# A change to a kernel

A Trainium2 kernel in raw Bass. Each change is traced through the code before it is run; then its result is given, and at the end why.

## The inputs

From the reference program:

~~~python
kernel_name = 'mk_perceiver_d2_seqx_r4_42bd12'
~~~

The reference program's inputs, by name, type and shape:

~~~text
x: float32 [1, 128, 256]
ctx_1024: float32 [1, 12544, 256]
mask_SxS_bc0: bool [128, 128]
L0_xattn_Wq: float32 [256, 256]
L0_xattn_Wk: float32 [256, 256]
L0_xattn_Wv: float32 [256, 256]
L0_xattn_hist_W: float32 [256, 512]
L0_xattn_hist_b: float32 [512]
L0_xattn_hist_ln_g: float32 [512]
L0_xattn_hist_ln_b: float32 [512]
L0_xattn_ctx_W1: float32 [512, 128]
L0_xattn_ctx_b1: float32 [128]
L0_xattn_ctx_W2: float32 [128, 1]
L0_xattn_ctx_b2: float32 [1]
L0_xattn_kg_W1: float32 [512, 256]
L0_xattn_kg_b1: float32 [256]
L0_xattn_kg_ln_g: float32 [256]
L0_xattn_kg_ln_b: float32 [256]
L0_xattn_kg_W2: float32 [256, 144]
L0_xattn_kg_b2: float32 [144]
L0_xattn_proj_W: float32 [256, 256]
L0_xattn_proj_b: float32 [256]
L0_attn_Wh: float32 [256, 256]
L0_attn_bh: float32 [256]
L0_attn_Wq: float32 [256, 256]
L0_attn_bq: float32 [256]
L0_attn_Wk: float32 [256, 256]
L0_attn_bk: float32 [256]
L0_attn_Wv: float32 [256, 256]
L0_attn_bv: float32 [256]
L0_attn_beta: float32 [256]
L0_attn_ln_w: float32 [256]
L0_attn_ln_b: float32 [256]
L0_attn_Wo: float32 [256, 256]
L0_attn_bo: float32 [256]
L0_ffn_Wg: float32 [16, 256]
L0_ffn_We_gate: float32 [16, 128, 256]
L0_ffn_We_up: float32 [16, 128, 256]
L0_ffn_We_down: float32 [16, 256, 128]
L0_ffn_Ws_gate: float32 [512, 256]
L0_ffn_Ws_up: float32 [512, 256]
L0_ffn_Ws_down: float32 [256, 512]
L0_ffn_Wsg: float32 [1, 256]
L1_xattn_Wq: float32 [256, 256]
L1_xattn_bq: float32 [256]
L1_xattn_Wo: float32 [256, 256]
L1_xattn_bo: float32 [256]
L1_attn_w_qkvff: float32 [1280, 256]
L1_attn_w_gated: float32 [256, 256]
L1_attn_b_gated: float32 [256]
L1_attn_w_proj: float32 [256, 256]
L1_attn_b_proj: float32 [256]
L1_attn_gn_w: float32 [256]
L1_attn_gn_b: float32 [256]
L1_attn_w_ff: float32 [256, 512]
L1_attn_rms_w: float32 [256]
L1_ffn_U1: float32 [256, 64]
L1_ffn_V1: float32 [64, 1024]
L1_ffn_b1: float32 [1024]
L1_ffn_U2: float32 [1024, 64]
L1_ffn_V2: float32 [64, 256]
L1_ffn_b2: float32 [256]
~~~

## The kernel

This version passes the check below. Parts that the changes do not touch are left out, as marked.

~~~python
from contextlib import ExitStack
import numpy as np
import concourse.bass as bass
from concourse import mybir
F32 = mybir.dt.float32
F32R = mybir.dt.float32r
U8 = mybir.dt.uint8
U32 = mybir.dt.uint32
ALU = mybir.AluOpType
ACT = mybir.ActivationFunctionType
AX_X = mybir.AxisListType.X
P = 128
T = 128
D = 256
KD = D // P
H = 16
HD = D // H
S = 12544
# ... lines 19 to 21 left out
CH = 256
# ... lines 23 to 28 left out
GW = GC * CH
GROUPS = [(8 * g, 8 * g + 8) for g in range(5)] + [(40, 44), (44, 48), (48, 49)]
NGR = len(GROUPS)
STEADY = 5
FRONT_SLOT = 12
# ... lines 34 to 40 stand in the diff
VW = HD + 1
TILES = S // P
UT = 4
UK = UT * P
EU = -(-TILES // UT)
EXPS = NG * EU
# ... lines 47 to 49 left out
LEAD = 3
# ... lines 51 to 57 left out
E = 16
ER = 4
FH = 1024
class Steps:
    def __init__(self, sem, names):
        self.sem, self.names, self.at = sem, names.split(), 0
    def done(self, ins, name):
        assert self.names[self.at] == name, (self.names[self.at], name)
        self.at += 1
        ins.then_inc(self.sem, 1)
    def wait(self, eng, name):
        eng.wait_ge(self.sem, self.names.index(name) + 1)
def wait_at(eng, sem, value):
    if isinstance(value, int) and value <= 0:
        return
    eng.wait_ge(sem, value)
# ... lines 74 to 89 left out
def step_plan():
    steps, placed, turned = [], EU + LEAD, 1
# ... lines 92 to 100 left out
def pack_columns(parts):
    at, out = 0, {}
    for name, width in parts:
        out[name] = (at, width)
        at += width
# ... lines 106 to 127 stand in the diff
    ("iota", E)])
HIST_COLS, N_HIST = pack_columns([
    ("W1", CT * P), ("W2", 1), ("b", CT), ("g", CT), ("beta", CT), ("b1", 1), ("b2", 1)])
L0_COLS, N_L0 = pack_columns([
    ("x_q", KD * D), ("x_k", KD * D), ("x_v", KD * D), ("x_proj", KD * D), ("kg1", CT * D), ("kg2", KD * H * 9),
    ("a_kvh", KD * 3 * D), ("a_q", KD * D), ("a_o", KD * D), ("gates", KD * (E + 1)), ("a_bq", KD),
    ("kg_g", D), ("kg_b", D), ("beta", D), ("ln_w", D), ("ln_b", D)])
L0_ROWS, N_ROWS0 = pack_columns([("kg_b1", D), ("kg_b2", H * 9), ("proj_b", D), ("a_kvh", 3 * D), ("a_bo", D)])
# ... lines 136 to 142 left out
FFN_PIECE = N_FFN // FFN_PIECES
# ... lines 144 to 150 left out
def constants():
    out = np.zeros((P, N_CONST), np.float32)
    def put(name, values):
        at, width = CONST_COLS[name]
# ... lines 155 to 161 left out
    for q in range(4):
        for hh in range(2):
            for d in range(HD):
                src = 32 * q + HD * hh + d
# ... lines 166 to 172 left out
def tables():
# ... lines 174 to 177 left out
    scale = (scale_vec[None, :] ** power[:, None]).astype(f)
# ... lines 179 to 190 left out
def build_kernel(nc, k_scratch, v_scratch, ones_scratch, ctx_t, x_in, mask_in, const_in, hist_in, l0_in, rows0_in, xw_in, x_bo_in, x_o_in, l1_in, rows1_in, v_in,
                 tables_in, out):
    with ExitStack() as outer:
        def sem(name):
            return outer.enter_context(nc.semaphore(name))
        def sb(name, shape, dt=F32, scope=outer):
            return scope.enter_context(nc.sbuf_tensor(name, shape, dt))
        bank = outer.enter_context(nc.psum_tensor("bank", [P, 8, 512], F32))
        const = sb("const", [P, N_CONST])
        x = sb("x", [P, D])
        xn = sb("xn", [P, D])
        xT = sb("xT", [P, KD, T])
# ... lines 203 to 206 left out
        mv = sb("mv", [P, 2])
        var_eps = sb("var_eps", [P, 1])
        rstd = sb("rstd", [P, 1])
        x_wts = sb("x_wts", [P, N_XW])
        def part(tile, cols, name, k=None):
            at, width = cols[name]
            view = tile[:, at:at + width]
            return view if k is None else view.rearrange("p (k n) -> p k n", k=k)
        ident = part(const, CONST_COLS, "ident")
        same_head = part(const, CONST_COLS, "same_head")
        head_col = same_head.rearrange("p (h d) -> p h d", d=HD)[:, :, 0]
        iota = part(const, CONST_COLS, "iota")
        ab = ExitStack()
        w0 = sb("w_l0", [P, N_L0], scope=ab)
# ... lines 221 to 229 left out
        cap = sb("cap", [P, T], scope=ab)
# ... lines 231 to 269 left out
        rows0 = sb("rows0", [1, N_ROWS0], scope=ab)
        lb = ExitStack()
        gone = sb("gone", [P, 1], scope=lb)
        q_blocks = sb("q_blocks", [P, KD, 8, T], scope=lb)
        kT = sb("kT", [P, KD, T], scope=lb)
        v0 = sb("v0", [P, D], scope=lb)
# ... lines 276 to 281 stand in the diff
        kern = sb("kern", [P, H, 9], scope=lb)
        kern_m = sb("kern_m", [P, H], scope=lb)
        s_max = sb("s_max", [P, H], scope=lb)
        s_sum = sb("s_sum", [P, H], scope=lb)
        o0 = sb("o0", [P, D], scope=lb)
        oT = sb("oT", [P, KD, T], scope=lb)
        lb.close()
        lc = ExitStack()
        k_sig = sb("k_sig", [P, D], scope=lc)
        v_lin = sb("v_lin", [P, D], scope=lc)
# ... lines 292 to 299 stand in the diff
        ld = ExitStack()
        e_gate = sb("e_gate", [P, E], scope=ld)
        e_log = sb("e_log", [P, E + 1], scope=ld)
        top8 = sb("top8", [P, 8], scope=ld)
        top_at = sb("top_at", [P, 8], U32, scope=ld)
# ... lines 305 to 315 left out
        q_f = sb("q_f", [P, KD, T], scope=le)
        q_h = sb("q_h", [P, KD, T], F32R, scope=le)
        q_l = sb("q_l", [P, KD, T], scope=le)
        q_max = sb("q_max", [P, NG, T], F32R, scope=le)
        q_stack = sb("q_stack", [P, NG, T], F32R, scope=le)
# ... lines 321 to 325 left out
        o1 = sb("o1", [P, D], scope=le)
        o1T = sb("o1T", [HD, H * T], scope=le)
# ... lines 328 to 346 left out
        xr = sb("xr", [P, D], scope=lf)
        xrT = sb("xrT", [P, KD, T], scope=lf)
        rot = sb("rot", [P, 3, 2 * D], scope=lf)
        qkT = sb("qkT", [P, 4, T], scope=lf)
        k_blocks = sb("k_blocks", [P, KD, 8, T], scope=lf)
        v1 = sb("v1", [P, D], scope=lf)
        scoreT = sb("scoreT", [P, H, T], scope=lf)
        ffT = sb("ffT", [P, CT, T], scope=lf)
# ... lines 355 to 357 left out
        gate1 = sb("gate1", [P, D], scope=lf)
        yT = sb("yT", [P, KD, T], scope=lf)
        pT = sb("pT", [64, T], scope=lf)
        hT = sb("hT", [P, FH // P, T], scope=lf)
# ... lines 362 to 366 left out
        ld_const, ld_hist, ld_small = sem("ld_const"), sem("ld_hist"), sem("ld_small")
        ld_l0, ld_mask, ld_l1 = sem("ld_l0"), sem("ld_mask"), sem("ld_l1")
        ld_xw, ld_xo, ld_ffn = sem("ld_xw"), sem("ld_xo"), sem("ld_ffn")
        stored = sem("stored")
        dve_own, act_own, pool_own = sem("dve_own"), sem("act_own"), sem("pool_own")
        pe_s = Steps(sem("pe_steps"), PE_STEPS)
        dve_s = Steps(sem("dve_steps"), DVE_STEPS)
        act_s = Steps(sem("act_steps"), ACT_STEPS)
        pool_s = Steps(sem("pool_steps"), POOL_STEPS)
        h_loaded = [sem("h_loaded0"), sem("h_loaded1")]
        h_high, h_low, h_proj, h_sq = sem("h_high"), sem("h_low"), sem("h_proj"), sem("h_sq")
        h_add2, h_add1, h_ms, h_ve, h_rs = sem("h_add2"), sem("h_add1"), sem("h_ms"), sem("h_ve"), sem("h_rs")
        h_bc, h_rw, h_nm, h_eh = sem("h_bc"), sem("h_rw"), sem("h_nm"), sem("h_eh")
        h_w1, h_hid, h_w2, h_lg = sem("h_w1"), sem("h_hid"), sem("h_w2"), sem("h_lg")
        h_gm, h_p, h_ws = sem("h_gm"), sem("h_p"), sem("h_ws")
# ... lines 382 to 385 left out
        def pairs_of(group):
            lo, hi = GROUPS[group]
            return range(lo // 2, -(-hi // 2))
        def pieces_of(group):
            lo, hi = GROUPS[group]
# ... lines 391 to 398 left out
        c_kp, c_kf, c_kh, c_kl = sem("c_kp"), sem("c_kf"), sem("c_kh"), sem("c_kl")
        c_vt, c_vc = sem("c_vt"), sem("c_vc")
        k_stored = [sem("k_stored0"), sem("k_stored1")]
        v_stored = [sem("v_stored0"), sem("v_stored1")]
        c_stack = [[sem(f"c_stack{b}{c}") for c in range(CHUNKS)] for b in range(2)]
        c_vals = [sem("c_vals0"), sem("c_vals1")]
        c_max, c_red, c_hm, c_nt = sem("c_max"), sem("c_red"), sem("c_hm"), sem("c_nt")
# ... lines 406 to 411 stand in the diff
        turn_at[0] = exp_ring.take()
        for exps, turns in step_plan():
            for e in exps:
                exp_at[e] = exp_ring.take()
            for s in turns:
# ... lines 417 to 419 left out
        def _(sp):
            sp.dma_start(const[:, :], const_in).then_inc(ld_const, 16)
# ... lines 422 to 438 left out
            for n in range(NCH + 8):
# ... lines 440 to 447 left out
                if n == 7:
# ... lines 449 to 451 left out
                    pool_s.wait(sp, "v_ones")
                    sp.dma_start(ones_scratch.rearrange("a (p k) -> (a p) k", k=TILES), ones_tile[:, :]).then_inc(c_ones, 16)
                if n % 6 == 5 and n // 6 - 1 in range(L0_PIECES):
                    lo = (n // 6 - 1) * L0_PIECE
                    hi = min(lo + L0_PIECE, N_L0)
                    sp.dma_start(w0[:, lo:hi], l0_in[:, lo:hi]).then_inc(ld_l0, 16)
            store_values(VG - 1)
            dve_s.wait(sp, "history_done")
            sp.dma_start(rows0[:, :], rows0_in).then_inc(ld_rows0, 16)
            for n in range(FFN_PIECES):
                lo = n * FFN_PIECE
                sp.dma_start(wf[:, lo:lo + FFN_PIECE],
                             l0_in[:, N_L0 + lo:N_L0 + lo + FFN_PIECE]).then_inc(ld_ffn, 16)
            def load_keys(s, c):
                cols = slice(c * CHUNK, (c + 1) * CHUNK)
                if s >= 2:
                    sp.wait_ge(c_sc, exp_at[EU * (s - 2) + ((c + 1) * CHUNK - 1) // UK][0] + 1)
                for at, which in ((0, 0), (HD, 1), (2 * HD + 1, 0)):
                    for hh in range(2):
                        row = 2 * HD * s + HD * hh
                        sp.dma_start(k_stack[s % 2][64 * hh + at:64 * hh + at + HD, cols].bitcast(F32),
                                     k_scratch[which, row:row + HD, cols]).then_inc(c_stack[s % 2][c], 16)
            def load_values(s):
                if s >= 2:
                    sp.wait_ge(c_wt, EU * (s - 1))
# ... lines 477 to 482 left out
            dve_s.wait(sp, "x1")
# ... lines 484 to 497 left out
            sp.wait_ge(c_sc, exp_at[EU * (NG - 1) - 1][0] + 1)
            sp.dma_start(x_o[:, :, :], x_o_in.rearrange("(k d) n -> d k n", d=HD)).then_inc(ld_xo, 16)
# ... lines 500 to 508 left out
        def _(pe):
            def product(out_ap, pairs):
                for n, (lhs, rhs) in enumerate(pairs):
                    last = nc.tensor.matmul(out_ap, lhs, rhs, start=(n == 0), stop=(n == len(pairs) - 1))
                return last
# ... lines 514 to 536 left out
            def spread_rstd(n):
                pe.wait_ge(h_rs, n + 1)
                wait_at(pe, h_rw, n)
                for s in range(2):
                    last = nc.tensor.matmul(bank[:, 4, s * HB:(s + 1) * HB], h_rstd[:, s:s + 1].broadcast_to([P, P]),
                                            ident, start=True, stop=True)
# ... lines 543 to 611 left out
            def bias(rows, cols, name, lo=0, width=None):
                at, n = cols[name]
                width = n if width is None else width
                return (ones_row[0:1, :], rows[0:1, at + lo:at + lo + width])
# ... lines 616 to 618 left out
            act_s.wait(pe, "xT1")
# ... lines 620 to 630 left out
            act_s.wait(pe, "kT0")
# ... lines 632 to 636 left out
            act_s.wait(pe, "kg_h")
# ... lines 638 to 640 left out
            dve_s.wait(pe, "kg_hT")
            pe_s.done(product(bank[:, 0, 0:H * 9], [(kg_hT[:, k], kg2[:, k]) for k in range(KD)]
                              + [bias(rows_kg, L0_ROWS, "kg_b2")]), "kg2")
            act_s.wait(pe, "v0")
            for n, name in ((0, "shift_down"), (1, "shift_up")):
                for b in range(4):
                    dve_s.wait(pe, f"att0_{b}")
                    if n == 1:
                        act_s.wait(pe, f"down0_{b}")
# ... lines 650 to 668 stand in the diff
            pe_s.done(product(bank[:, 1, 0:D], [(oT[:, k], wo[:, k]) for k in range(KD)]
                              + [bias(rows0, L0_ROWS, "proj_b")]), "proj0")
# ... lines 671 to 685 stand in the diff
                                 start=True, stop=True)
            for m in range(KD):
# ... lines 688 to 697 stand in the diff
            pe_s.done(product(bank[:, 2, 0:D], [(gT[:, k], ao[:, k]) for k in range(KD)]
                              + [bias(rows0, L0_ROWS, "a_bo")]), "proj1")
            turn("xn3", xn, "xn3_t")
            dve_s.wait(pe, "xT3")
            wg = part(w0, L0_COLS, "gates", KD)
            pe_s.done(product(bank[:, 1, 0:E + 1], [(xT[:, k], wg[:, k]) for k in range(KD)]), "gates")
# ... lines 704 to 733 left out
            contract(ROUNDS - 1)
            turn("xn4", xn, "xn4_t")
            dve_s.wait(pe, "xT4")
            xw = part(x_wts, XW_COLS, "x_w", KD)
            for m in range(KD):
# ... lines 739 to 750 stand in the diff
                wait_at(pe, c_red, max_freed(m))
                if u == 0 and s < 2:
                    pe.wait_ge(c_fill[s], 32)
                lo, hi = u * UK, min(u * UK + UK, S)
                if u == 0 or (hi - 1) // CHUNK > (lo - 1) // CHUNK:
                    pe.wait_ge(c_stack[s % 2][(hi - 1) // CHUNK], 96 * (s // 2 + 1))
                for hh, at in enumerate(max_banks(m)):
                    last = nc.tensor.matmul(bank[:, at, 0:hi - lo], q_max[head_rows[hh], s, :],
                                            k_stack[s % 2][head_rows[hh], lo:hi], start=True, stop=True)
                last.then_inc(c_max, 1)
# ... lines 761 to 781 left out
            def weigh(e):
# ... lines 783 to 787 left out
                for t, k in enumerate(unit_tiles(u)):
                    for hh in range(2):
                        at = 32 * (2 * hh + k % 2)
                        last = nc.tensor.matmul(bank[at:at + 32, SUM_BANK, 0:T],
                                                vals[:, s % 2, hh, k * VW:k * VW + 32],
# ... lines 793 to 800 stand in the diff
            for exps, turns in step_plan():
                ahead = [m for m in range(exps[0] + EU + LEAD, exps[-1] + EU + LEAD + 1) if m < EXPS]
                for m in ahead[0:1]:
                    maximum(m)
                for e in exps:
# ... lines 806 to 824 left out
            dve_s.wait(pe, "o1")
# ... lines 826 to 829 left out
            dve_s.wait(pe, "o1T")
# ... lines 831 to 835 left out
            dve_s.wait(pe, "xT5")
            qkv, ff, gated, wp = (part(w1, L1_COLS, n, KD) for n in ("qkv", "ff", "gated", "proj"))
            wff = part(w1, L1_COLS, "w_ff", CT)
            dve_s.wait(pe, "xr")
# ... lines 840 to 844 left out
            dve_s.wait(pe, "xrT")
# ... lines 846 to 851 left out
            dve_s.wait(pe, "rot")
# ... lines 853 to 855 left out
            dve_s.wait(pe, "k_blocks5")
            for h in range(H):
                if h == 0:
                    act_s.wait(pe, "ffT")
# ... lines 860 to 884 left out
            act_s.wait(pe, "hT")
# ... lines 886 to 889 left out
        def _(act):
            own = [0]
            def link(ins):
                own[0] += 1
                ins.then_inc(act_own, 1)
                act.wait_ge(act_own, own[0])
            A = nc.scalar.activation
# ... lines 897 to 910 left out
            def features(i, c):
# ... lines 912 to 915 left out
                A(eh[:, group % 2, c, at:at + width], normed[:, i % 2, c, 0:width], ACT.Gelu,
                  bias=v_hist["beta"][:, c:c + 1], scale=v_hist["g"][:, c:c + 1]).then_inc(h_eh, 1)
            def squares(n, half):
# ... lines 919 to 921 left out
                for c in (2 * half, 2 * half + 1):
                    ins = A(square[:, c, :], bank[:, 2 * (n % 2) + half, (c % 2) * CH:(c % 2 + 1) * CH], ACT.Square,
                            bias=b_centered[:, c:c + 1])
                ins.then_inc(h_sq, 1)
            def widen(n):
                act.wait_ge(h_bc, n + 1)
                wait_at(act, h_nm, CT * n)
                A(rstd_wide[:, :], bank[:, 4, 0:CH], ACT.Copy).then_inc(h_rw, 1)
            def weights(group):
                lo, hi = GROUPS[group]
                gb, cols = lo // GC % 2, slice(lo % GC * CH, (lo % GC + hi - lo) * CH)
                act.wait_ge(h_gm, group + 1)
                A(logits[:, gb, cols], logits[:, gb, cols], ACT.Exp,
                  bias=group_stats[:, group, MAX_COL:MAX_COL + 1],
                  accum_out=group_stats[:, group, SUM_AT:SUM_AT + 1]).then_inc(h_p, 1)
            def keys_full(n):
# ... lines 938 to 940 left out
                for m in range(KD):
                    ins = A(k_full[:, n % 2, m, :], bank[:, 7, m * CH:(m + 1) * CH], ACT.Identity, bias=xb[:, m:m + 1])
                ins.then_inc(c_kf, 1)
            def values_copy(n):
# ... lines 945 to 948 left out
                if n == 0:
                    pool_s.wait(act, "v_ones")
                A(vst[:, group % 2, :, at:at + 2, 0:HD].rearrange("p h t d -> p t h d"),
                  bank[:, 7, :].rearrange("p (t h d) -> p t h d", t=2, h=H), ACT.Copy).then_inc(c_vc, 1)
# ... lines 953 to 1002 left out
            dve_s.wait(act, "kg_n")
            act_s.done(A(kg_h[:, :], kg_n[:, :], ACT.Gelu), "kg_h")
            dve_s.wait(act, "kern_shift")
            act_s.done(A(kern[:, :, :], kern[:, :, :], ACT.Exp), "kern_e")
            for n, name in ((0, "shift_down"), (1, "shift_up")):
                for b in range(4):
                    pe_s.wait(act, f"{name}{b}")
# ... lines 1010 to 1025 stand in the diff
            act_s.done(A(e_gate[:, :], e_log[:, 0:E], ACT.Exp, bias=g_neg[:, :]), "e_gate")
            act_s.done(A(s_gate[:, :], e_log[:, E:E + 1], ACT.Exp, scale=-1.0), "s_gate_e")
            for r in range(E // ER + 1):
                pe_s.wait(act, f"expand{r}")
                if r >= 2:
# ... lines 1031 to 1041 stand in the diff
                ins.then_inc(c_exp, 1)
            def exponentials(e):
                n, at = exp_at[e]
                width = T * len(unit_tiles(e % EU))
                act.wait_ge(c_sc, n + 1)
                wait_at(act, c_wt, e - NPB + 1)
                A(prob[:, e % NPB, :, 0:width], bank[:, at:at + 2, 0:width], ACT.Exp).then_inc(c_exp, 1)
            def sums_copy(s):
                act.wait_ge(c_wt, EU * (s + 1))
                A(o_part[:, s, :], bank[:, SUM_BANK, 0:T], ACT.Copy).then_inc(c_ev, 1)
# ... lines 1052 to 1065 left out
            pe_s.wait(act, "ff5")
            act.wait_ge(ld_l1, 64)
            dve_s.wait(act, "xrT")
# ... lines 1069 to 1072 left out
            for c in range(FH // P):
                ins = A(hT[:, c, :], bank[:, 2 + c // 4, (c % 4) * T:(c % 4 + 1) * T], ACT.Gelu_apprx_tanh,
                        bias=b1[:, c:c + 1])
            act_s.done(ins, "hT")
        @block.gpsimd
        def _(pool):
# ... lines 1079 to 1082 left out
            pool_s.wait(pool, "half_power")
            pool.wait_ge(ld_const, 16)
            dve_s.wait(pool, "hist_weights")
            nc.gpsimd.memset(vst[:, :, :, :, HD:VW], 1.0).then_inc(pool_own, 1)
            pool_s.done(nc.gpsimd.memset(ones_tile[:, :], 1.0), "v_ones")
            def low_part(n, b):
                pool.wait_ge(h_high, n + 1)
                wait_at(pool, h_ws, n - 2 * GC)
                TT(hc_low[:, b], hc_raw[:, b], hc_high[:, b].bitcast(F32), ALU.subtract).then_inc(h_low, 1)
            def deviation(n):
                pool.wait_ge(h_ve, n + 1)
                wait_at(pool, h_bc, n)
                TT(h_rstd[:, :], h_var[:, :], half_power[:, 0:1].broadcast_to([P, 2]), ALU.pow).then_inc(h_rs, 1)
# ... lines 1096 to 1116 left out
        def _(dve):
            V = nc.vector
            own = [0]
            def link(ins):
                own[0] += 1
                ins.then_inc(dve_own, 1)
                dve.wait_ge(dve_own, own[0])
            def done(ins, name):
                dve_s.done(ins, name)
                dve_s.wait(dve, name)
            V.memset(ones_row[:, :], 1.0).then_inc(dve_own, 1)
            V.memset(ones[:, :], 1.0).then_inc(dve_own, 1)
            V.memset(group_stats[:, :, :], 0.0).then_inc(dve_own, 1)
# ... lines 1130 to 1164 left out
            def normalise(n, half):
                b, at = n % 2, n % 2 * CH
                dve.wait_ge(h_rw, n + 1)
                for c in (2 * half, 2 * half + 1):
                    wait_at(dve, h_eh, CT * (n // 2 - 2) + c + 1)
                    V.scalar_tensor_tensor(out=normed[:, n // 2 % 2, c, at:at + CH],
                                           in0=bank[:, 2 * b + half, (c % 2) * CH:(c % 2 + 1) * CH],
                                           scalar=b_centered[:, c:c + 1], in1=rstd_wide[:, :],
                                           op0=ALU.add, op1=ALU.mult).then_inc(h_nm, 1)
            def logit(i):
# ... lines 1175 to 1180 left out
                V.tensor_scalar(logits[:, gb, at:at + width], bank[:, 6, 0:width], v_hist["b2"], None, ALU.add,
                                ALU.max, accum_out=pair_max[:, gb, i % GP:i % GP + 1]).then_inc(h_lg, 1)
                if i == pairs_of(group)[-1]:
                    dve.wait_ge(h_lg, i + 1)
                    V.tensor_reduce(group_stats[:, group, MAX_COL:MAX_COL + 1],
                                    pair_max[:, gb, pairs_of(group)[0] % GP:i % GP + 1], AX_X,
                                    ALU.max, negate=True).then_inc(h_gm, 1)
            def weighted_sum(group, half, c, lo, width):
                gb = GROUPS[group][0] // GC % 2
                dve.wait_ge(h_p, group + 1)
                part_of = eh[:, gb, c, lo:lo + width]
# ... lines 1192 to 1200 left out
            def spread_x(name):
# ... lines 1202 to 1206 left out
                else:
                    pool_s.wait(dve, "rstd1")
# ... lines 1209 to 1254 left out
            act_s.wait(dve, "g_w")
# ... lines 1256 to 1263 left out
            link(V.tensor_reduce(cc[:, :], g_cc[:, :, :].rearrange("p g (h c) -> p c (g h)", c=CT), AX_X, ALU.add))
            link(V.tensor_scalar(cc[:, :], cc[:, :], g_one[:, :], None, ALU.mult))
            done(V.tensor_copy(cc_wide[:, :, :], cc[:, :].unsqueeze(2).broadcast_to([P, CT, P])), "cc_wide")
            for b in range(2):
                dve.wait_ge(k_stored[b], 32 * ((NCH + 1 - b) // 2))
# ... lines 1269 to 1282 stand in the diff
            def turned(b):
                return bank[:, b, 0:D].rearrange("p (k t) -> p k t", k=KD)
            dve.wait_ge(ld_const, 16)
            def head_blocks(out, b, m, name=None):
                ins = V.tensor_tensor(out[:, m], b.unsqueeze(1).broadcast_to([P, 8, T]),
                                      head_col.unsqueeze(2).broadcast_to([P, 8, T]), ALU.mult)
                link(ins) if name is None else done(ins, name)
            def att_rows(b):
                pe_s.wait(dve, f"scores0_{b}")
                done(V.scalar_tensor_tensor(out=att[:, 1, 4 * b:4 * b + 4, 1:T + 1],
                                            in0=bank[:, 4 + b, :].rearrange("p (h t) -> p h t", t=T), scalar=HD ** -0.5,
                                            in1=keep[:, :].unsqueeze(1).broadcast_to([P, 4, T]),
                                            op0=ALU.mult, op1=ALU.mult), f"att0_{b}")
            pe_s.wait(dve, "qkv0")
# ... lines 1297 to 1306 stand in the diff
            att_rows(1)
            pe_s.wait(dve, "kg_t")
            done(V.tensor_copy(kg_hT[:, :, :], turned(0)), "kg_hT")
            att_rows(2)
            att_rows(3)
            pe_s.wait(dve, "kg2")
            kp = bank[:, 0, 0:H * 9].rearrange("p (h n) -> p h n", n=9)
            link(V.tensor_reduce(kern_m[:, :], kp, AX_X, ALU.max))
            done(V.tensor_tensor(kern[:, :, :], kp, kern_m[:, :].unsqueeze(2).broadcast_to([P, H, 9]), ALU.subtract),
                 "kern_shift")
            act_s.wait(dve, "kern_e")
            link(V.tensor_reduce(kern_m[:, :], kern[:, :, :], AX_X, ALU.add))
# ... lines 1319 to 1354 stand in the diff
            spread = lambda a: a.unsqueeze(2).broadcast_to([P, H, HD])
            done(V.tensor_tensor(heads(o0[:, :]), heads(bank[:, 7, 0:D]), spread(s_sum[:, :]), ALU.mult), "o0")
            pe_s.wait(dve, "o0_t")
            done(V.tensor_copy(oT[:, :, :], turned(0)), "o0T")
# ... lines 1359 to 1381 stand in the diff
            done(V.scalar_tensor_tensor(out=x[:, :], in0=bank[:, 2, 0:D], scalar=0.0, in1=x[:, :], op0=ALU.max,
                                        op1=ALU.add), "x2")
            norm_turn(3)
            pe_s.wait(dve, "gates")
            link(V.tensor_copy(e_log[:, :], bank[:, 1, 0:E + 1]))
# ... lines 1387 to 1393 left out
            act_s.wait(dve, "s_gate_e")
# ... lines 1395 to 1400 left out
            def hidden_units(r):
                act_s.wait(dve, f"silu{r}")
# ... lines 1403 to 1406 left out
            def mix(r):
                pe_s.wait(dve, f"contract{r}")
                last = r == E // ER
                for n in range(1 if last else ER):
                    w = s_gate[:, :] if last else score[:, r * ER + n:r * ER + n + 1]
                    ins = V.scalar_tensor_tensor(out=x[:, :], in0=bank[:, 6 + n // 2, (n % 2) * D:(n % 2 + 1) * D],
# ... lines 1413 to 1424 left out
            norm_turn(4)
            xb = part(x_wts, XW_COLS, "x_b")
            link(V.memset(neg_max[:, :, :].bitcast(F32), 0.0))
            link(V.memset(vals[:, :, :, TILES * VW:], 0.0))
            pe_s.wait(dve, "q4")
# ... lines 1430 to 1443 stand in the diff
                if u == 0:
                    wait_at(dve, c_hm, s - 1)
                dve.wait_ge(c_max, m + 1)
                at = max_banks(m)
                if s == 0:
                    V.tensor_reduce(unit_max[:, 0, u, :], bank[:, at[0]:at[0] + 2, 0:width], AX_X, ALU.max,
                                    negate=True).then_inc(c_red, 2)
                else:
                    for hh in range(2):
                        V.tensor_reduce(unit_max[:, s % 2, u, hh:hh + 1], bank[:, at[hh], 0:width], AX_X, ALU.max,
                                        negate=True).then_inc(c_red, 1)
# ... lines 1455 to 1468 left out
            done(V.tensor_tensor(heads(o1[:, :]), flat_acc[:, :, 0:HD], spread(o_den[:, :]), ALU.mult), "o1")
            pe_s.wait(dve, "o1_t")
            done(V.tensor_copy(o1T[:, :].rearrange("p (b t) -> p b t", b=4), bank[0:HD, 0:4, :]), "o1T")
            pe_s.wait(dve, "proj4")
            done(V.tensor_tensor(x[:, :], x[:, :], bank[:, 1, 0:D], ALU.add), "x5")
# ... lines 1474 to 1476 left out
            pool_s.wait(dve, "rms5")
# ... lines 1478 to 1482 left out
            pe_s.wait(dve, "xr_t")
            done(V.tensor_copy(xrT[:, :, :], turned(1)), "xrT")
            pe_s.wait(dve, "qkv5")
# ... lines 1486 to 1490 left out
            done(V.tensor_tensor(rot[:, 0, :], rot[:, 1, :], rot[:, 2, :], ALU.add), "rot")
            pe_s.wait(dve, "rot_t")
# ... lines 1493 to 1509 left out
            pool_s.wait(dve, "gn_rstd")
# ... lines 1511 to 1513 left out
            act_s.wait(dve, "gate1")
# ... lines 1515 to 1527 left out
def kernel(**inputs):
# ... lines 1529 to 1539 left out
    X, A, F = "L0_xattn_", "L0_attn_", "L0_ffn_"
# ... lines 1541 to 1543 left out
    kvh = np.concatenate([a[A + n][:, by_head] for n in ("Wk", "Wv", "Wh")], 1)
# ... lines 1545 to 1550 left out
    rows0 = np.concatenate([a[X + "kg_b1"], a[X + "kg_b2"], a[X + "proj_b"]]
# ... lines 1552 to 1580 left out
~~~

## The check

Each version is built for the chip and then run in the instruction-level simulator with its race detector on. The run must end, and the outputs must be finite and agree with the reference within bounds. A version can fail by a data race, a semaphore race, a deadlock, NaN or inf, wrong values, a read of memory that it has not written, or a refusal by the build. The simulator fills memory that was never written with NaN and refuses most reads of bytes that still belong to an earlier tile. The race detector takes semaphore waits and drains, with what follows from them, as order. Queue order serves between TensorE's matmuls and transposes, except in the row-tile case below; on another engine it does not order a compute instruction's write after an earlier compute instruction's read, whatever the distance. It also counts as data races, when nothing orders them, two engines on one PSUM bank and 32-partition quadrant, reads included; two matmuls from different row tiles of one tiling mode into one bank and quadrant; and two Pool instructions in which different Q7 cores both read or both write the same 16 partitions, the cores being counted from each operand's start partition. A wait on an engine's compute instruction covers its earlier compute instructions. Most reads of SBUF or PSUM bytes last written under another tensor's name are refused, padding included.

## Change 1, to the kernel above

~~~diff
--- before.py
+++ after.py
@@ -34,7 +34,9 @@
 C2 = 512
 CT = C2 // P
 SUM_AT, MAX_COL, N_STAT = 2 * CT, 2 * CT + 1, 2 * CT + 2
-QH = 4
+HEAD_SETS = ((0, 4), (11, 14), (4, 8), (14, 16), (8, 11))
+SUM_SETS = {1: 5, 3: 6}
+NTAP = 6
 TAPS = (3, 4, 5, 0, 1, 2, 6, 7, 8)
 ROW_TOKENS = D // HD
 NG = H // 2
@@ -106,22 +108,23 @@
     return out, at
 PE_STEPS = """
 bias_mean xn1_t qkv0 kg1 scores0_0 scores0_1 scores0_2 scores0_3 kg_t kg2 shift_down0 shift_down1 shift_down2
-shift_down3 shift_up0 shift_up1 shift_up2 shift_up3 prob_t0 prob_t1 prob_t2 prob_t3 pv0 o0_t proj0 xn2_t qkvh1
+shift_down3 shift_up0 shift_up1 shift_up2 shift_up3 prob_t0 prob_t1 prob_t2 prob_t3 prob_t4 pv0 o0_t proj0 xn2_t
+kv_lin qkvh1
 kv1 num_den gated1_t proj1 xn3_t gates expand0 expand1 contract0 expand2 contract1 expand3 contract2 expand4
-contract3 contract4 xn4_t q4 q4_stack o1_t proj4 xn5_t xr_t gated5 qkv5 ff5 rot_t scores5_0 scores5_1 scores5_2
+contract3 contract4 xn4_t q4 q4_stack0 q4_stack1 q4_stack2 q4_stack3 o1_t proj4 xn5_t xr_t gated5 qkv5 ff5 rot_t scores5_0 scores5_1 scores5_2
 scores5_3 y5 y5_t proj5 xn6_t p6 h6 q6 out6"""
 ACT_STEPS = """
 g_w xT1 kT0 v0 kg_h kern_e
-down0_0 down0_1 down0_2 down0_3 up0_0 up0_1 up0_2 up0_3 prob0_0 prob0_1 prob0_2 prob0_3 kq1
-e_gate s_gate_e silu0 silu1 silu2 silu3 silu4 ffT gate1 hT"""
+down0_0 down0_1 down0_2 down0_3 up0_0 up0_1 up0_2 up0_3 prob0_0 prob0_1 prob0_2 prob0_3 prob0_4 k_sig
+kq1 e_gate s_gate_e silu0 silu1 silu2 silu3 silu4 q_stack ffT gate1 hT"""
 POOL_STEPS = """
 half_power v_ones rstd1 rstd_kg rstd2 rstd_att rstd3 rstd4 rstd5 rms5 gn_rstd rstd6"""
 DVE_STEPS = """
 hist_constants hist_weights x_parts mask var1 xn1 g_shift cc_wide history_done q_blocks0 var_kg kg_n att0_0 att0_1
-kg_hT att0_2 att0_3 kern_shift kernels s_max0 s_max1 probT0 s_max2 probT1 s_max3
-probT2 probT3 o0 o0T x1 var2 xn2 xT2 v1
+kg_hT att0_2 att0_3 kern_shift kernels s_max0 s_max2 s_max1 probT0 s_max3 probT1
+probT2 s_max4 probT3 probT4 o0 o0T x1 var2 xn2 xT2 v1
 kv_blocks var_att gated1 gT x2 var3 xn3 xT3 g_neg hid0 hid1 mixed0 hid2 mixed1 hid3 mixed2 hid4 mixed3 x3 var4
-xn4 xT4 q4_parts q_max q_stack o1 o1T x5 var5 xn5 xT5 ss5 xr xrT rot k_blocks5 scoreT0 scoreT1 scoreT2
+xn4 xT4 q4_high q4_parts q_max0 o1 o1T x5 var5 xn5 xT5 ss5 xr xrT rot k_blocks5 scoreT0 scoreT1 scoreT2
 scoreT3 gn_var y5n yT x5b var6 xn6 xT6 pT qT2 x6"""
 CONST_COLS, N_CONST = pack_columns([
     ("ident", P), ("same_head", P), ("shift_down", P), ("shift_up", P), ("sel_high", 4 * P), ("sel_low", 4 * P),
@@ -276,6 +279,7 @@
         att = sb("att", [P, 3, H, T + 2], scope=lb)
         conv = sb("conv", [P, H, T], scope=lb)
         probT = sb("probT", [P, H, T], scope=lb)
+        tap_part = sb("tap_part", [P, NTAP, T], scope=lb)
         kg_n = sb("kg_n", [P, D], scope=lb)
         kg_h = sb("kg_h", [P, D], scope=lb)
         kg_hT = sb("kg_hT", [P, KD, P], scope=lb)
@@ -292,8 +296,10 @@
         h_beta = sb("h_beta", [P, D], scope=lc)
         q_sig = sb("q_sig", [P, KD, T], scope=lc)
         kv = sb("kv", [P, KD, P], scope=lc)
-        k_sum = sb("k_sum", [P, KD, P], scope=lc)
-        den = sb("den", [P, D], scope=lc)
+        k_sum = sb("k_sum", [P, KD, 8], scope=lc)
+        den = sb("den", [P, H], scope=lc)
+        gain1 = sb("gain1", [P, D], scope=lc)
+        shift1 = sb("shift1", [P, D], scope=lc)
         att1 = sb("att1", [P, D], scope=lc)
         gT = sb("gT", [P, KD, T], scope=lc)
         lc.close()
@@ -406,6 +412,7 @@
         c_sc, c_exp, c_wt = sem("c_sc"), sem("c_exp"), sem("c_wt")
         c_ev, c_ot, c_fill, ld_rows0 = sem("c_ev"), sem("c_ot"), [sem("c_fill0"), sem("c_fill1")], sem("ld_rows0")
         ld_kg = sem("ld_kg")
+        c_tap, c_acc = sem("c_tap"), sem("c_acc")
         c_ones = sem("c_ones")
         exp_ring = Ring(EXP_BANKS)
         exp_at, turn_at = {}, {}
@@ -650,19 +657,42 @@
                     pe_s.done(nc.tensor.matmul(bank[:, 1 + b, :], part(const, CONST_COLS, name),
                                                att[:, 1, 4 * b:4 * b + 4, 1:T + 1], start=True, stop=True),
                               f"{name}{b}")
+            tap_at = [0]
+            def sum_taps(b):
+                lo, hi = HEAD_SETS[b]
+                for h in range(lo, hi):
+                    for tap in TAPS:
+                        n = tap_at[0]
+                        tap_at[0] += 1
+                        pe.wait_ge(c_tap, n + 1)
+                        nc.tensor.matmul(bank[:, SUM_SETS[b], (h - lo) * T:(h - lo + 1) * T], ident,
+                                         tap_part[:, n % NTAP, :], start=(tap == TAPS[0]),
+                                         stop=(tap == TAPS[-1])).then_inc(c_acc, 1)
+            def turn_probs(b):
+                lo, hi = HEAD_SETS[b]
+                act_s.wait(pe, f"prob0_{b}")
+                for h in range(lo, hi):
+                    last = nc.tensor.transpose(bank[:, b, (h - lo) * T:(h - lo + 1) * T], conv[:, h, :], ident)
+                pe_s.done(last, f"prob_t{b}")
+            def values0(b):
+                dve_s.wait(pe, f"probT{b}")
+                for h in range(*HEAD_SETS[b]):
+                    last = nc.tensor.matmul(bank[:, 7, h * HD:(h + 1) * HD], probT[:, h, :], v0[:, h * HD:(h + 1) * HD],
+                                            start=True, stop=True)
+                return last
+            sum_taps(1)
+            turn_probs(0)
+            sum_taps(3)
             pe.wait_ge(ld_rows0, 16)
-            for h in range(H):
-                if h % 4 == 0:
-                    act_s.wait(pe, f"prob0_{h // 4}")
-                last = nc.tensor.transpose(bank[:, h // 4, (h % 4) * T:(h % 4 + 1) * T], conv[:, h, :], ident)
-                if h % 4 == 3:
-                    pe_s.done(last, f"prob_t{h // 4}")
-            for h in range(H):
-                if h % 4 == 0:
-                    dve_s.wait(pe, f"probT{h // 4}")
-                last = nc.tensor.matmul(bank[:, 7, h * HD:(h + 1) * HD], probT[:, h, :], v0[:, h * HD:(h + 1) * HD],
-                                        start=True, stop=True)
-            pe_s.done(last, "pv0")
+            turn_probs(1)
+            turn_probs(2)
+            values0(0)
+            turn_probs(3)
+            values0(1)
+            values0(2)
+            turn_probs(4)
+            values0(3)
+            pe_s.done(values0(4), "pv0")
             turn("o0", o0, "o0_t")
             dve_s.wait(pe, "o0T")
             wo = part(w0, L0_COLS, "x_proj", KD)
@@ -671,15 +701,15 @@
             turn("xn2", xn, "xn2_t")
             dve_s.wait(pe, "xT2")
             kvh, aq, ao = part(w0, L0_COLS, "a_kvh", KD), part(w0, L0_COLS, "a_q", KD), part(w0, L0_COLS, "a_o", KD)
-            product(bank[:, 2, :], [(xT[:, k], kvh[:, k, 0:2 * D]) for k in range(KD)]
-                    + [bias(rows0, L0_ROWS, "a_kvh", 0, 2 * D)])
+            pe_s.done(product(bank[:, 2, :], [(xT[:, k], kvh[:, k, 0:2 * D]) for k in range(KD)]
+                              + [bias(rows0, L0_ROWS, "a_kvh", 0, 2 * D)]), "kv_lin")
             product(bank[:, 3, 0:D], [(xT[:, k], kvh[:, k, 2 * D:3 * D]) for k in range(KD)]
                     + [bias(rows0, L0_ROWS, "a_kvh", 2 * D, D)])
             for m in range(KD):
                 last = product(bank[:, 4, m * T:(m + 1) * T],
                                [(aq[:, k, m * P:(m + 1) * P], xT[:, k]) for k in range(KD)])
             pe_s.done(last, "qkvh1")
-            act_s.wait(pe, "kq1")
+            act_s.wait(pe, "k_sig")
             dve_s.wait(pe, "v1")
             for m in range(KD):
                 nc.tensor.matmul(bank[:, 5, m * P:(m + 1) * P], k_sig[:, m * P:(m + 1) * P], v_lin[:, m * P:(m + 1) * P],
@@ -688,10 +718,11 @@
                 last = nc.tensor.matmul(bank[:, 6, m:m + 1], k_sig[:, m * P:(m + 1) * P], ones[:, :],
                                         start=True, stop=True)
             pe_s.done(last, "kv1")
+            act_s.wait(pe, "kq1")
             dve_s.wait(pe, "kv_blocks")
             for m in range(KD):
-                nc.tensor.matmul(bank[:, 0, m * P:(m + 1) * P], q_sig[:, m], kv[:, m], start=True, stop=True)
-                last = nc.tensor.matmul(bank[:, 1, m * P:(m + 1) * P], q_sig[:, m], k_sum[:, m], start=True, stop=True)
+                nc.tensor.matmul(bank[:, 1, m * 8:(m + 1) * 8], q_sig[:, m], k_sum[:, m], start=True, stop=True)
+                last = nc.tensor.matmul(bank[:, 0, m * P:(m + 1) * P], q_sig[:, m], kv[:, m], start=True, stop=True)
             pe_s.done(last, "num_den")
             turn("gated1", att1, "gated1_t", at=7)
             dve_s.wait(pe, "gT")
@@ -739,12 +770,15 @@
                 last = product(bank[:, 1, m * T:(m + 1) * T],
                                [(xw[:, k, m * P:(m + 1) * P], xT[:, k]) for k in range(KD)])
             pe_s.done(last, "q4")
-            dve_s.wait(pe, "q4_parts")
+            dve_s.wait(pe, "q4_high")
             for q in range(4):
-                last = product(bank[:, 6 + q // 2, (q % 2) * 2 * T:(q % 2 + 1) * 2 * T],
-                               [(part(const, CONST_COLS, "sel_high")[:, q * P:(q + 1) * P], q_h[:, :, :].bitcast(F32)),
-                                (part(const, CONST_COLS, "sel_low")[:, q * P:(q + 1) * P], q_l[:, :, :])])
-            pe_s.done(last, "q4_stack")
+                out_q = bank[:, 6 + q // 2, (q % 2) * 2 * T:(q % 2 + 1) * 2 * T]
+                nc.tensor.matmul(out_q, part(const, CONST_COLS, "sel_high")[:, q * P:(q + 1) * P],
+                                 q_h[:, :, :].bitcast(F32), start=True, stop=False)
+                if q == 0:
+                    dve_s.wait(pe, "q4_parts")
+                pe_s.done(nc.tensor.matmul(out_q, part(const, CONST_COLS, "sel_low")[:, q * P:(q + 1) * P],
+                                           q_l[:, :, :], start=False, stop=True), f"q4_stack{q}")
             head_rows = [slice(64 * hh, 64 * hh + HEAD_ROWS) for hh in range(2)]
             def maximum(m):
                 s, u = divmod(m, EU)
@@ -793,8 +827,11 @@
                                                 prob[:, e % NPB, hh, t * T:(t + 1) * T],
                                                 start=(k < 2), stop=(k >= TILES - 2))
                 last.then_inc(c_wt, 1)
-            dve_s.wait(pe, "q_max")
-            for m in range(EU + LEAD):
+            dve_s.wait(pe, "q_max0")
+            for m in range(EU):
+                maximum(m)
+            act_s.wait(pe, "q_stack")
+            for m in range(EU, EU + LEAD):
                 maximum(m)
             turn_maxima(0)
             waiting = []
@@ -1010,16 +1047,32 @@
                     act_s.done(A(att[:, 2 * n, 4 * b:4 * b + 4, 1:T + 1],
                                  bank[:, 1 + b, :].rearrange("p (h t) -> p h t", t=T), ACT.Copy),
                                ("down0_", "up0_")[n] + str(b))
-            for h in range(H):
-                if h % QH == 0:
-                    dve_s.wait(act, f"s_max{h // QH}")
-                ins = A(conv[:, h, :], conv[:, h, :], ACT.Exp, bias=s_max[:, h:h + 1], accum_out=s_sum[:, h:h + 1])
-                if h % QH == QH - 1:
-                    act_s.done(ins, f"prob0_{h // QH}")
+            tap_at = [0]
+            def taps(b):
+                act_s.wait(act, "up0_3")
+                dve_s.wait(act, "kernels")
+                for h in range(*HEAD_SETS[b]):
+                    for tap in TAPS:
+                        n = tap_at[0]
+                        tap_at[0] += 1
+                        wait_at(act, c_acc, n - NTAP + 1)
+                        A(tap_part[:, n % NTAP, :], att[:, tap // 3, h, tap % 3:tap % 3 + T], ACT.Copy,
+                          scale=kern[:, h, tap:tap + 1]).then_inc(c_tap, 1)
+            def probabilities(b):
+                dve_s.wait(act, f"s_max{b}")
+                for h in range(*HEAD_SETS[b]):
+                    ins = A(conv[:, h, :], conv[:, h, :], ACT.Exp, bias=s_max[:, h:h + 1], accum_out=s_sum[:, h:h + 1])
+                act_s.done(ins, f"prob0_{b}")
+            taps(1)
+            probabilities(0)
+            taps(3)
+            for b in range(1, len(HEAD_SETS)):
+                probabilities(b)
+            pe_s.wait(act, "kv_lin")
+            dve_s.wait(act, "xT2")
+            act_s.done(A(k_sig[:, :], bank[:, 2, 0:D], ACT.Sigmoid), "k_sig")
+            abq = part(w0, L0_COLS, "a_bq")
             pe_s.wait(act, "qkvh1")
-            dve_s.wait(act, "xT2")
-            link(A(k_sig[:, :], bank[:, 2, 0:D], ACT.Sigmoid))
-            abq = part(w0, L0_COLS, "a_bq")
             link(A(q_sig[:, 0, :], bank[:, 4, 0:T], ACT.Sigmoid, bias=abq[:, 0:1]))
             act_s.done(A(q_sig[:, 1, :], bank[:, 4, T:2 * T], ACT.Sigmoid, bias=abq[:, 1:2]), "kq1")
             dve_s.wait(act, "g_neg")
@@ -1031,11 +1084,19 @@
                     dve_s.wait(act, f"hid{r - 2}")
                 act_s.done(A(silu[:, r % 2], bank[:, 2 + 2 * (r % 2), :].rearrange("p (n t) -> p n t", t=T), ACT.Silu),
                            f"silu{r}")
+            pe_s.wait(act, "q4_stack3")
+            dve_s.wait(act, "q_max0")
+            stacked = bank[:, 6:8, :].rearrange("p b (q m t) -> p (b q) m t", q=2, t=T)
+            def by_pair(tile):
+                return tile.rearrange("p (m q) t -> p q m t", m=KD)
+            for q in range(1, 4):
+                A(by_pair(q_max[:, :, :])[:, q], stacked[:, q], ACT.Copy)
+            act_s.done(A(by_pair(q_stack[:, :, :]), stacked, ACT.Copy), "q_stack")
             def maxima_row(s):
                 n, at = turn_at[s]
                 act.wait_ge(c_sc, n + 1)
                 if s == 0:
-                    dve_s.wait(act, "q_stack")
+                    act_s.wait(act, "q_stack")
                 for hh in range(2):
                     row = 64 * hh + MAX_ROW
                     ins = A(q_stack[row:row + 1, s, :], bank[row:row + 1, at, 0:T], ACT.Copy)
@@ -1269,14 +1330,13 @@
                 dve.wait_ge(v_stored[b], 16 * ((VG + 1 - b) // 2))
             dve.wait_ge(pe_s.sem, 1)
             done(V.memset(gone[:, :], 0.0), "history_done")
-            def layer_norm(n, src=None):
-                src = x if src is None else src
+            def layer_stats(n, src):
                 link(V.bn_stats(stats6[:, :], src))
                 link(V.bn_aggr(mv[:, :], stats6[:, :]))
                 done(V.tensor_scalar(var_eps[:, :], mv[:, 1:2], LN_EPS, None, ALU.add), f"var{n}")
+            def norm_turn(n):
+                layer_stats(n, x[:, :])
                 pool_s.wait(dve, f"rstd{n}")
-            def norm_turn(n):
-                layer_norm(n, x[:, :])
                 done(V.tensor_scalar(xn[:, :], x[:, :], mv[:, 0:1], rstd[:, :], ALU.subtract, ALU.mult), f"xn{n}")
                 pe_s.wait(dve, f"xn{n}_t")
                 done(V.tensor_copy(xT[:, :, :], turned(0)), f"xT{n}")
@@ -1297,10 +1357,12 @@
             head_blocks(q_blocks, bank[:, 1, 0:T], 0)
             head_blocks(q_blocks, bank[:, 1, T:2 * T], 1, "q_blocks0")
             pe_s.wait(dve, "kg1")
-            layer_norm("_kg", bank[:, 0, 0:D])
-            link(V.tensor_scalar(kg_n[:, :], bank[:, 0, 0:D], mv[:, 0:1], rstd[:, :], ALU.subtract, ALU.mult))
-            link(V.tensor_tensor(kg_n[:, :], kg_n[:, :], part(w0, L0_COLS, "kg_g"), ALU.mult))
-            done(V.tensor_tensor(kg_n[:, :], kg_n[:, :], part(w0, L0_COLS, "kg_b"), ALU.add), "kg_n")
+            layer_stats("_kg", bank[:, 0, 0:D])
+            link(V.scalar_tensor_tensor(out=kg_n[:, :], in0=bank[:, 0, 0:D], scalar=mv[:, 0:1],
+                                        in1=part(w0, L0_COLS, "kg_g"), op0=ALU.subtract, op1=ALU.mult))
+            pool_s.wait(dve, "rstd_kg")
+            done(V.scalar_tensor_tensor(out=kg_n[:, :], in0=kg_n[:, :], scalar=rstd[:, :], in1=part(w0, L0_COLS, "kg_b"),
+                                        op0=ALU.mult, op1=ALU.add), "kg_n")
             link(V.memset(att[:, :, :, 0:1], 0.0))
             link(V.memset(att[:, :, :, T + 1:T + 2], 0.0))
             att_rows(0)
@@ -1319,36 +1381,53 @@
             link(V.reciprocal(kern_m[:, :], kern_m[:, :]))
             done(V.tensor_tensor(kern[:, :, :], kern[:, :, :], kern_m[:, :].unsqueeze(2).broadcast_to([P, H, 9]),
                                  ALU.mult), "kernels")
-            def conv_quarter(b):
-                heads_of = range(QH * b, QH * b + QH)
-                for tap in TAPS:
+            def conv_taps(b, part_of):
+                lo, hi = HEAD_SETS[b]
+                for tap in part_of:
                     if b == 0 and tap == 0:
                         act_s.wait(dve, "down0_3")
                     if b == 0 and tap == 6:
                         act_s.wait(dve, "up0_3")
-                    for h in heads_of:
+                    for h in range(lo, hi):
                         src = att[:, tap // 3, h, tap % 3:tap % 3 + T]
                         if tap == TAPS[0]:
                             ins = V.tensor_scalar(conv[:, h, :], src, kern[:, h, tap:tap + 1], None, ALU.mult)
                         else:
-                            dve.wait_ge(dve_own, own[0] - QH + 1)
+                            dve.wait_ge(dve_own, own[0] - (hi - lo) + 1)
                             ins = V.scalar_tensor_tensor(out=conv[:, h, :], in0=src, scalar=kern[:, h, tap:tap + 1],
                                                          in1=conv[:, h, :], op0=ALU.mult, op1=ALU.add)
                         ins.then_inc(dve_own, 1)
                         own[0] += 1
-                dve.wait_ge(dve_own, own[0])
-                mine = conv[:, QH * b:QH * b + QH, :]
-                link(V.tensor_tensor(mine, mine, cap[:, :].unsqueeze(1).broadcast_to([P, QH, T]), ALU.min))
-                done(V.tensor_reduce(s_max[:, QH * b:QH * b + QH], mine, AX_X, ALU.max, negate=True), f"s_max{b}")
+            def conv_max(b):
+                lo, hi = HEAD_SETS[b]
+                mine = conv[:, lo:hi, :]
+                taps_of = mine
+                if b in SUM_SETS:
+                    dve.wait_ge(c_acc, len(TAPS) * (hi - HEAD_SETS[1][0]))
+                    taps_of = bank[:, SUM_SETS[b], 0:(hi - lo) * T].rearrange("p (h t) -> p h t", t=T)
+                else:
+                    dve.wait_ge(dve_own, own[0])
+                link(V.tensor_tensor(mine, taps_of, cap[:, :].unsqueeze(1).broadcast_to([P, hi - lo, T]), ALU.min))
+                done(V.tensor_reduce(s_max[:, lo:hi], mine, AX_X, ALU.max, negate=True), f"s_max{b}")
             def prob_turned(b):
+                lo, hi = HEAD_SETS[b]
                 pe_s.wait(dve, f"prob_t{b}")
-                done(V.tensor_copy(probT[:, 4 * b:4 * b + 4, :], bank[:, b, :].rearrange("p (h t) -> p h t", t=T)),
+                done(V.tensor_copy(probT[:, lo:hi, :], bank[:, b, 0:(hi - lo) * T].rearrange("p (h t) -> p h t", t=T)),
                      f"probT{b}")
-            conv_quarter(0)
-            for b in range(1, 4):
-                conv_quarter(b)
-                prob_turned(b - 1)
+            conv_taps(0, TAPS)
+            conv_max(0)
+            conv_taps(2, TAPS)
+            conv_max(2)
+            conv_max(1)
+            prob_turned(0)
+            conv_taps(4, TAPS[:5])
+            conv_max(3)
+            prob_turned(1)
+            prob_turned(2)
+            conv_taps(4, TAPS[5:])
+            conv_max(4)
             prob_turned(3)
+            prob_turned(4)
             pe_s.wait(dve, "pv0")
             link(V.reciprocal(s_sum[:, :], s_sum[:, :]))
             heads = lambda a: a.rearrange("p (h d) -> p h d", d=HD)
@@ -1359,23 +1438,27 @@
             pe_s.wait(dve, "proj0")
             done(V.tensor_tensor(x[:, :], x[:, :], bank[:, 1, 0:D], ALU.add), "x1")
             norm_turn(2)
+            act_s.wait(dve, "k_sig")
+            done(V.tensor_copy(v_lin[:, :], bank[:, 2, D:2 * D]), "v1")
             pe_s.wait(dve, "qkvh1")
-            act_s.wait(dve, "kq1")
             link(V.tensor_tensor(h_beta[:, :], bank[:, 3, 0:D], part(w0, L0_COLS, "beta"), ALU.add))
-            done(V.tensor_copy(v_lin[:, :], bank[:, 2, D:2 * D]), "v1")
             pe_s.wait(dve, "kv1")
-            link(V.tensor_tensor(kv[:, :, :], turned(5), same_head.unsqueeze(1).broadcast_to([P, KD, P]), ALU.mult))
             link(V.tensor_copy(gT[:, 0, 0:KD], bank[:, 6, 0:KD]))
-            done(V.tensor_tensor(k_sum[:, :, :], same_head.unsqueeze(1).broadcast_to([P, KD, P]),
-                                 gT[:, 0, 0:KD].unsqueeze(2).broadcast_to([P, KD, P]), ALU.mult), "kv_blocks")
+            link(V.tensor_tensor(k_sum[:, :, :], head_col.unsqueeze(1).broadcast_to([P, KD, 8]),
+                                 gT[:, 0, 0:KD].unsqueeze(2).broadcast_to([P, KD, 8]), ALU.mult))
+            done(V.tensor_tensor(kv[:, :, :], turned(5), same_head.unsqueeze(1).broadcast_to([P, KD, P]), ALU.mult),
+                 "kv_blocks")
+            link(V.tensor_tensor(gain1[:, :], h_beta[:, :], part(w0, L0_COLS, "ln_w"), ALU.mult))
+            link(V.tensor_tensor(shift1[:, :], h_beta[:, :], part(w0, L0_COLS, "ln_b"), ALU.mult))
             pe_s.wait(dve, "num_den")
-            link(V.reciprocal(den[:, :], bank[:, 1, 0:D]))
-            link(V.tensor_tensor(att1[:, :], bank[:, 0, 0:D], den[:, :], ALU.mult))
-            layer_norm("_att", att1[:, :])
-            link(V.tensor_scalar(att1[:, :], att1[:, :], mv[:, 0:1], rstd[:, :], ALU.subtract, ALU.mult))
-            link(V.tensor_tensor(att1[:, :], att1[:, :], part(w0, L0_COLS, "ln_w"), ALU.mult))
-            link(V.tensor_tensor(att1[:, :], att1[:, :], part(w0, L0_COLS, "ln_b"), ALU.add))
-            done(V.tensor_tensor(att1[:, :], att1[:, :], h_beta[:, :], ALU.mult), "gated1")
+            link(V.reciprocal(den[:, :], bank[:, 1, 0:H]))
+            link(V.tensor_tensor(heads(att1[:, :]), heads(bank[:, 0, 0:D]), spread(den[:, :]), ALU.mult))
+            layer_stats("_att", att1[:, :])
+            link(V.scalar_tensor_tensor(out=att1[:, :], in0=att1[:, :], scalar=mv[:, 0:1], in1=gain1[:, :],
+                                        op0=ALU.subtract, op1=ALU.mult))
+            pool_s.wait(dve, "rstd_att")
+            done(V.scalar_tensor_tensor(out=att1[:, :], in0=att1[:, :], scalar=rstd[:, :], in1=shift1[:, :],
+                                        op0=ALU.mult, op1=ALU.add), "gated1")
             pe_s.wait(dve, "gated1_t")
             done(V.tensor_copy(gT[:, :, :], turned(7)), "gT")
             pe_s.wait(dve, "proj1")
@@ -1430,14 +1513,10 @@
             for m in range(KD):
                 link(V.tensor_scalar(q_f[:, m], bank[:, 1, m * T:(m + 1) * T], xb[:, m:m + 1], HD ** -0.5, ALU.add,
                                      ALU.mult))
-            link(V.tensor_copy(q_h[:, :, :], q_f[:, :, :]))
+            done(V.tensor_copy(q_h[:, :, :], q_f[:, :, :]), "q4_high")
             done(V.tensor_tensor(q_l[:, :, :], q_f[:, :, :], q_h[:, :, :].bitcast(F32), ALU.subtract), "q4_parts")
-            pe_s.wait(dve, "q4_stack")
-            stacked = bank[:, 6:8, :].rearrange("p b (q m t) -> p (b q) m t", q=2, t=T)
-            def by_pair(tile):
-                return tile.rearrange("p (m q) t -> p q m t", m=KD)
-            done(V.tensor_copy(by_pair(q_max[:, :, :]), stacked), "q_max")
-            done(V.tensor_copy(by_pair(q_stack[:, :, :]), stacked), "q_stack")
+            pe_s.wait(dve, "q4_stack0")
+            done(V.tensor_copy(q_max[:, 0:NG:4, :], bank[:, 6, 0:2 * T].rearrange("p (m t) -> p m t", t=T)), "q_max0")
             def reduce_unit(m):
                 s, u = divmod(m, EU)
                 width = min(UK, S - u * UK)
~~~

### Trace

1. The diff, hunk by hunk.
- Constants: `QH` goes; `HEAD_SETS` (5 sets over 16 heads), `SUM_SETS = {1: 5, 3: 6}` and `NTAP = 6` come.
- Step lists: new names `prob_t4`, `kv_lin`, `q4_stack0..3`, `prob0_4`, `k_sig`, ACT `q_stack`, `s_max4`, `probT4`, `q4_high`, `q_max0`.
- Buffers: `tap_part` [P,6,T] in `lb`. In `lc`, `k_sum` and `den` shrink, and `gain1` and `shift1` are new.
- Semaphores: `c_tap`, `c_acc`.
- PE: `sum_taps` into banks 5 and 6; `turn_probs` into banks 0..4; `values0` into bank 7; `kv_lin` marked on bank 2; `num_den` with an 8-wide `k_sum`; the q4 stacking split by q over banks 6 and 7; the maxima wait split.
- ACT: `taps`, `probabilities`, an earlier `k_sig`, and copies of the stacked queries to `q_max` and `q_stack`.
- DVE: `layer_stats`, a split convolution, fused norms, and a `q_max0` copy from bank 6.

2. Do the step names match issue order? DVE runs max0, max2, max1, probT0, max3, probT1, probT2, max4, probT3, probT4, and the list reads `s_max0 s_max2 s_max1 probT0 s_max3 probT1 probT2 s_max4 probT3 probT4`. PE gives prob_t0 to prob_t4, then pv0. ACT gives prob0_0 to prob0_4, k_sig, kq1. All three agree.

3. Tap ring. ACT write n takes slot n%6 after `wait_at(act, c_acc, n - NTAP + 1)`. n=0..5 have no wait. n=6 waits for 1, which is the matmul that read slot 0. n=26, the last of set 1, waits for 21, the reader of n=20 in slot 2. n=44 waits for 39, the reader of n=38. PE waits `c_tap >= n+1`. Set 1 has 3·9 = 27 products and set 3 has 2·9 = 18. `conv_max(1)` waits 9·(14−11) = 27 and `conv_max(3)` waits 9·(16−11) = 45. The counts are exact.

4. Could the accumulation groups spoil each other in bank 5? Head 11 runs all nine taps before head 12 starts with `start=True`. The Trainium skill's PSUM page says a first matmul clears the bits of the bank but not the data, so finished heads keep their values. Old readers of banks 5 and 6 are `att_rows(1)` and `att_rows(2)`, both before `kernels`, for which ACT waits before the first tap.

5. Can this section deadlock? PE order is sums 1, turn 0, sums 3, turns 1 and 2, values 0, turn 3, values 1 and 2, turn 4, values 3 and 4. Turn 3 needs s_max3, which on DVE follows probT0 and so needs only turn 0. Turn 4 needs s_max4, which follows probT2 and needs turn 2. Both turns are earlier on PE. ACT issues taps(3) after probabilities(0), which needs only s_max0. The chain has no cycle.

6. DVE in-place taps. For a set of 3, the previous write of the same head is number own−2, and the wait is `own[0] - (hi - lo) + 1` = own−2. Between the two parts of set 4 a `link` from `conv_max(3)` waits for the full count. With last tap writes k−2, k−1, k and the link at k+1, every old write has finished. The next tap's first head last wrote at k+2, own is k+4, and the wait is k+2. Correct.

7. Turned banks. Bank 0 was last read for `kern` before s_max0. Banks 1..4 were last read by ACT at `up0_*`, which precede prob0_0 on ACT, for which PE waits. `prob_turned(b)` reads a bank that PE does not write again until later dependent steps. Transposing set 4 into bank 4 does not touch the bank 3 read.

8. Attention 1. ACT reads bank 2 after `kv_lin` while PE writes banks 3 and 4. DVE reads bank 2 only after `act_s.wait(dve, "k_sig")`, so the two readers are ordered. PE waits `k_sig` and `v1`, then `kq1` and `kv_blocks`. `k_sum[:, m]` is [P,8] and its outputs fill `bank[:, 1, 0:16]`, matching `den` [P,H]. DVE `kv_blocks` comes after the linked `k_sum`.

9. Norm algebra. ((a−mean)·rstd·w + b)·h equals (a−mean)·(w·h)·rstd + b·h, with `gain1` and `shift1` written before use. For kg, (a−mean)·g·rstd + b is the old value. The `rstd_kg` and `rstd_att` waits stand before the first read of `rstd`. The `lc` total moves by −240−240+512 = +32 words, and the `lb` tensors beneath are dead once `proj0` is done.

10. Query stacking. PE loops q over 0..3 with `out_q = bank[:, 6 + q // 2, (q % 2) * 2 * T:...]`:
- q=0: bank 6, columns 0..255; high, wait `q4_parts`, low, increment `q4_stack0`.
- q=1: bank 6, columns 256..511; its two matmuls have no wait, as `if q == 0` guards the only one.
- q=2 and q=3: bank 7.
DVE runs `pe_s.wait(dve, "q4_stack0")` and then copies `bank[:, 6, 0:2 * T]` to `q_max[:, 0:NG:4, :]`. Is anything ordering q=1 against this read? PE's next wait on DVE is `dve_s.wait(pe, "q_max0")`, after the whole loop. DVE waits only for q=0. So PE writes bank 6 on all partitions while DVE may read bank 6 on all partitions. The columns are disjoint, but the PSUM page of the Trainium skill says disjoint columns of one bank and quadrant still collide, and the check counts this. The q=1 matmuls follow the increment immediately, so nothing closes the suspicion: a PSUM bank race.

11. The remaining copies. ACT waits `q4_stack3` and `q_max0`, so it is ordered after both PE and DVE on banks 6 and 7. It writes pairs 1–3 and 5–7 of `q_max`, while `q_max0` holds 0 and 4. The first EU maxima use pair 0, and the rest wait for ACT's `q_stack`. The body of `max_banks` is left out, so whether maxima touch banks 6 or 7 during the ACT copy is not judged.

12. Weighing. Everything before the query stacking closes on printed lines. The bank 6 pair, PE q=1 writes against the DVE `q_max0` read, is unordered on every schedule, and nothing earlier competes with it. The forecast is a data race reported on PSUM bank 6.

Verdict before the run: it fails with a data race (chance of passing: 4 in 100).

### Result

The version failed with a data race.

~~~text
PsumBankConflict: PSUM bank conflict (core 0): DVE READ(bank) and the earlier PE WRITE(bank) both use PSUM bank 6, partitions 0-31, and nothing orders them: the earlier instruction is PE instruction #2549 and engine DVE is only synchronized with PE instructions through #2547.
Prior Instruction I-4018 :  PE Matmult out=[dt.float32@bank_set+3328:[[4096, 128], [1, 256]]] in=[dt.float32@q_l_set:[[256, 128], [1, 256]], dt.float32@const_set+1152:[[1552, 128], [1, 128]]] start_tensor_calc=False stop_tensor_calc=True tile_size=(128, 128) tile_position=(0, 0)  update:S[pe_steps]++1
Current Instruction I-12819 : DVE TensorCopy wait:S[pe_steps]>=48 out=[dt.float32r@q_max_set:[[1024, 128], [512, 2], [1, 128]]] in=[dt.float32@bank_set+3072:[[4096, 128], [1, 256]]]  update:S[dve_steps]++1
~~~

## Trying a fix

Step 10 found this fault. The reader's `pe_steps>=48` is `q4_stack0`, covering PE through #2547. PE #2549 is q=1's closing matmul at +3328, bank 6, columns 256-511; the copy reads from +3072 in that bank. The reader must wait for `q4_stack1`, bank 6's last writer.

~~~diff
--- before.py
+++ after.py
@@ -1516,5 +1516,5 @@
             done(V.tensor_copy(q_h[:, :, :], q_f[:, :, :]), "q4_high")
             done(V.tensor_tensor(q_l[:, :, :], q_f[:, :, :], q_h[:, :, :].bitcast(F32), ALU.subtract), "q4_parts")
-            pe_s.wait(dve, "q4_stack0")
+            pe_s.wait(dve, "q4_stack1")
             done(V.tensor_copy(q_max[:, 0:NG:4, :], bank[:, 6, 0:2 * T].rearrange("p (m t) -> p m t", t=T)), "q_max0")
             def reduce_unit(m):
~~~

Step 49, `q4_stack1`, follows all four bank 6 matmuls; q=2 and q=3 write bank 7, so the DVE copy has bank 6 alone, and ACT waits for `q_max0`. No count or space changes, and PE needs nothing from `q_max0` before step 49. The remaining risk is the first EU maxima beside ACT's reads of banks 6 and 7. The passing version likely kept early maxima off those banks, since its `q_stack` copy was equally unawaited, but `max_banks` is left out. Chance of passing: 84 in 100.

The patched version passed the check.

The pass confirms that waiting for `q4_stack1` orders the reported pair; the patched version was not run on a chip. The patch cures the fault. It gives up the copy's overlap with the two q=1 matmuls and keeps that with q=2 and q=3. Putting q=0 in a bank of its own would also part the two accesses, but the printed lines do not show that a bank is free there, and ACT's `q_stack` copy, which takes all four q from the `stacked` view of banks 6 and 7, would have to change. The forecast's reason for the early maxima guesses at the left-out `max_banks`; this run reported no conflict there.

## Why change 1 failed

The deciding rule stands in the check, the message and the Trainium skill's PSUM page: two engines may not use one bank and 32-partition quadrant at once, disjoint columns included. The kernel before the change marked `q4_stack` only after all four products, so neither bank had a stacking write left when DVE read it.

A chip would be harmed if the accesses overlap: the page reports status 1004 and mostly wrong data for the colliding read. That timing was not run.

The trace in hindsight. The forecast was right, and step 10 decided it.

Step 5 is false in "so needs only turn 0": `conv_max(3)` also waits for 5·9 = 45 on `c_acc`, thus for `sum_taps(1)` and `sum_taps(3)`. Both stand before `turn_probs(3)` on PE, so its finding of no cycle holds.

Step 11 left open whether maxima touch banks 6 or 7 during the ACT copies, because `max_banks` is not printed. The failing run does not settle this. The patched version kept those lines and passed, so the check found no conflict there. No second fault was named.

To carry over. When one completion mark over several matmuls is split so that a reader can start earlier, map each remaining matmul to its PSUM bank and quadrant. A later one in the reader's bank and quadrant races with a reader on another engine, even at disjoint columns, unless something else orders the two.
